# A change to a kernel

A Trainium2 kernel in Tile. Each change is traced through the code before it is run; then its result is given, and at the end why.

## The inputs

From the reference program:

~~~python
kernel_name = 'mk_conv_seq_d2_conv_nchw192_8c7def'
~~~

The reference program's inputs, by name, type and shape:

~~~text
x: float32 [16, 192, 56, 56]
L0_conv_norm1_g: float32 [192]
L0_conv_norm1_b: float32 [192]
L0_conv_qkv_w: float32 [192, 576]
L0_conv_qkv_b: float32 [576]
L0_conv_proj_w: float32 [192, 192]
L0_conv_proj_b: float32 [192]
L0_conv_rel_bias: float32 [169, 6]
L0_conv_norm2_g: float32 [192]
L0_conv_norm2_b: float32 [192]
L0_conv_fc1_w: float32 [192, 768]
L0_conv_fc1_b: float32 [768]
L0_conv_fc2_w: float32 [768, 192]
L0_conv_fc2_b: float32 [192]
L1_conv_w1: float32 [48, 192]
L1_conv_gamma: float32 [48]
L1_conv_beta: float32 [48]
L1_conv_running_mean: float32 [48]
L1_conv_running_var: float32 [48]
L1_conv_w2: float32 [1728, 48]
L1_conv_b2: float32 [1728]
L1_conv_bias: float32 [192]
~~~

## The kernel

This version passes the check below. Parts that the changes do not touch are left out, as marked.

~~~python
from contextlib import ExitStack
import concourse.bass as bass
import concourse.tile as tile
from concourse import mybir
from concourse.masks import make_identity
from concourse._compat import with_exitstack
F32 = mybir.dt.float32
AF = mybir.ActivationFunctionType
ALU = mybir.AluOpType
AX = mybir.AxisListType
DIM, HEADS, HD = 192, 6, 32
G = 3
IMG = 56
NTOK = IMG * IMG
WS, SHIFT = 7, 3
NWIN = IMG // WS
N = WS * WS
UT = NWIN * N
PW = 64 + N
NU = 4
LR = NU * WS
HID = 4 * DIM
NFC = HID // 128
RED = DIM // 4
NTAP = 4
SCALE = HD ** -0.5
EPS = 1e-5
MASKED = -3.0e38
HT = UT // 2
TL = 32
QL = 25
class Keys(tuple):
    pass
def flat(keys):
    return [x for k in keys for x in (k if isinstance(k, Keys) else (k,))]
class Plan:
    def __init__(self):
        self.ops = []
        self.writer, self.readers = {}, {}
    def add(self, eng, dur, fn, reads=(), writes=(), lag=0.0, slack=60.0, by=None):
        i = len(self.ops)
        deps = set()
        reads, writes = flat(reads), flat(writes)
        for k in reads:
            if k in self.writer:
                deps.add(self.writer[k])
        for k in writes:
            if k in self.writer:
                deps.add(self.writer[k])
            deps.update(self.readers.get(k, ()))
        for k in reads:
            self.readers.setdefault(k, []).append(i)
        for k in writes:
            self.writer[k] = i
            self.readers[k] = []
        deps.discard(i)
        self.ops.append((eng, dur, fn, sorted(deps), lag, slack, by))
    def order(self):
# ... lines 59 to 76 left out
        after = [[] for _ in range(n)]
# ... lines 78 to 85 left out
        at = 0
# ... lines 87 to 91 left out
        while done < n:
            best = None
            for e in engines:
                if e == "PE":
                    if at == len(pe) or pe[at] not in waiting[e]:
                        continue
                    i = pe[at]
# ... lines 99 to 151 left out
):
    nc = tc.nc
    B = x.shape[0]
    S = B * NU
    ctx.enter_context(nc.allow_non_contiguous_dma(reason="parameters, once"))
    const = ctx.enter_context(tc.tile_pool(name="const", bufs=1))
    dram = ctx.enter_context(tc.tile_pool(name="dram", bufs=1, space=bass.MemoryType.DRAM))
    rsd = [dram.tile([8, HT], F32, tag=f"rsd{i}", name=f"rsd{i}") for i in range(2)]
    relrows = dram.tile([N, N * HEADS], F32, tag="relrows", name="relrows")
    psp = ctx.enter_context(tc.tile_pool(name="psp", bufs=1, space=bass.MemoryType.PSUM))
    def sb(name, *shape):
        return const.tile(list(shape), F32, tag=name, name=name)
    ps = [psp.tile([128, 2, 512], F32, tag=f"ps{i}", name=f"ps{i}") for i in range(4)]
    plan = Plan()
    add = plan.add
    taken = [0]
    def bank():
        i = taken[0] % 4
        taken[0] += 1
        return ps[i], Keys((("ps", i, 0), ("ps", i, 1)))
    xt = [sb(f"x{i}", 128, G, LR + 1, IMG) for i in range(3)]
    yt = [sb(f"y{i}", 128, LR // 2, IMG) for i in range(2)]
# ... lines 174 to 181 left out
    xs1 = sb("xs1", 128, G, UT)
# ... lines 183 to 186 left out
    kbd = sb("kbd", 128, 2, NWIN, 2, N)
# ... lines 188 to 192 left out
    vb = sb("vb", 128, 2, 8, G, TL)
    o1 = sb("o1", 128, 2, NWIN, N)
    o2 = sb("o2", 128, 2, NWIN // 2, N)
# ... lines 196 to 199 left out
    m2 = sb("m2", 128, HT)
# ... lines 201 to 235 left out
    def P(j):
        return slice(64 * j, 64 * j + 64)
    def X(s):
        b, u = divmod(s, NU)
        return [("x", b % 3, u, i) for i in range(3)]
    def rows(s):
        b, u = divmod(s, NU)
        return xt[b % 3][:, :, 1 + WS * u : 1 + WS * u + WS, :]
    def load(s, by=None, lag=8.0):
        b, u = divmod(s, NU)
        t = xt[b % 3]
# ... lines 247 to 251 left out
        else:
            parts += [(1, 0, IMG - first, first), (1, IMG - first, WS, 0)]
        for h, lo, hi, at in parts:
            def go(h=h, lo=lo, hi=hi, at=at):
                nc.sync.dma_start(
                    t[P(h), :, 1 + WS * u + lo : 1 + WS * u + hi, :],
                    xv[:, :, at : at + hi - lo, :],
                )
            add("SP", 0.2 * (hi - lo), go, writes=[("x", b % 3, u, h) if lo == 0 else ("x", b % 3, u, 2)], lag=lag, by=by)
    def statistics(n, s):
        xv = rows(s).rearrange("p g r c -> p g (r c)")
# ... lines 263 to 269 left out
        for k, src, keys in ((0, xv, X(s)), (1, sq, ["sq"])):
            f = fold[:, n, k]
            def go(src=src, f=f):
                nc.gpsimd.tensor_tensor(f, src[:, 0], src[:, 1], ALU.add)
            def go2(src=src, f=f):
                nc.gpsimd.tensor_tensor(f, f, src[:, 2], ALU.add)
            add("POOL", 1.0, go, keys, [("f", n, k)])
            add("POOL", 1.0, go2, keys + [("f", n, k)], [("f", n, k)])
    def deviations(norms):
        p, pk = bank()
        lanes = slice(64 * norms[0], 64 * norms[-1] + 64)
        def product():
            for k in range(2):
                for n in norms:
                    for h in range(2):
                        c = 64 * n + 32 * h
                        nc.tensor.matmul(
                            p[c : c + 32, k, 0:HT],
                            blk,
                            fold[:, n, k, h * HT : (h + 1) * HT],
                            start=True,
                            stop=True,
                            tile_position=(0, c),
                        )
        keys = [("f", n, k) for n in norms for k in range(2)]
        add("PE", 0.33 * len(norms), product, keys + ["blk"], [pk])
        add(
            "ACT",
            0.4,
            lambda: nc.scalar.activation(m2[lanes], p[lanes, 0, 0:HT], AF.Square),
            [pk],
            ["m2"],
        )
        add(
            "DVE",
            0.36,
            lambda: nc.vector.tensor_tensor(
                m2[lanes], p[lanes, 1, 0:HT], m2[lanes], ALU.subtract
            ),
            [pk, "m2"],
            ["m2"],
        )
        add(
            "ACT",
            0.45,
            lambda: nc.scalar.activation(m2[lanes], m2[lanes], AF.Ln, bias=eps_t[lanes]),
            ["m2", "eps", "table"],
            ["m2"],
        )
        add(
            "ACT",
            0.4,
            lambda: nc.scalar.activation(rs[lanes], m2[lanes], AF.Exp, scale=-0.5),
            ["m2", "table"],
            ["rs"],
        )
# ... lines 326 to 328 left out
        def away():
            lo, hi = 4 * norms[0], 4 * norms[-1] + 4
            nc.sync.dma_start(d[lo:hi], rs[lanes][::16])
        add("SP", 0.65, away, ["rs"], [dk], lag=4.5)
        dv = d.rearrange("(k a) t -> a k t", a=2)
        ks = slice(2 * norms[0], 2 * norms[-1] + 2)
        for ab in range(2):
            def go(ab=ab):
                src = dv[ab, ks].rearrange("(o k) t -> o k t", o=1)
                dst = rb[P(ab)].rearrange("p n (h t) -> p (n h) t", h=2)
                nc.sync.dma_start(dst[:, ks], src.broadcast_to([64, src.shape[1], HT]))
            add("SP", 0.65, go, [dk], [("rb", n, ab) for n in norms], lag=4.0)
    def full_deviations():
        p, pk = bank()
        def product():
            for k in range(2):
                nc.tensor.matmul(p[:, k, 0:UT], full, fold[:, 0, k], start=True, stop=True)
# ... lines 346 to 371 left out
    def RB(n):
        return [("rb", n, ab) for ab in range(2)]
    def scaled1(s):
# ... lines 375 to 380 left out
            def go(g=g):
                nc.gpsimd.tensor_tensor(
                    d[:, g, 0 : nf * N].rearrange("p (w r c) -> p w r c", r=WS, c=WS),
                    xv[:, g, :, cs].rearrange("p r (w c) -> p w r c", c=WS),
                    rv[:, :, cs].rearrange("p r (w c) -> p w r c", c=WS),
                    ALU.mult,
                )
# ... lines 388 to 390 left out
        for lo, hi, at in ((0, WS - SHIFT, IMG - WS + SHIFT), (WS - SHIFT, WS, 0)):
            def go(lo=lo, hi=hi, at=at):
                nc.gpsimd.tensor_tensor(
                    last[:, :, :, lo:hi],
                    xv[:, :, :, at : at + hi - lo],
                    rg[:, :, :, at : at + hi - lo].broadcast_to([128, G, WS, hi - lo]),
                    ALU.mult,
                )
            add("POOL", 0.35, go, X(s) + RB(0), [("xs1", "w", lo)])
    def XS1(s):
        return [("xs1", g) for g in range(G)] + [
            ("xs1", "w", 0),
            ("xs1", "w", WS - SHIFT),
        ]
    def scaled2(s):
        xv = rows(s).rearrange("p g r c -> p g (r c)")
        for g in range(G):
            def go(g=g):
                nc.gpsimd.tensor_tensor(xs2[:, g], xv[:, g], rb[:, 1], ALU.mult)
            add("POOL", 1.05, go, X(s) + RB(1), [("xs2", g)])
    def lhs_qk(ab, g, i):
        return wqkv[P(ab), g, i * 128 : (i + 1) * 128]
    def queries_keys(s, parts):
        d = xs1
        for i in parts:
            p, pk = bank()
            def product(i=i, p=p):
                for g in range(G):
                    for ab in range(2):
                        nc.tensor.matmul(
                            p[:, ab, 0:UT],
                            lhs_qk(ab, g, i),
                            d[P(ab), g, 0:UT],
                            start=(g == 0),
                            stop=(g == G - 1),
                            tile_position=(64 * ab, 0),
                        )
            add("PE", 1.98, product, XS1(s) + ["wqkv"], [pk])
            if i == 0:
                for h, lo, hi in ((0, 0, QL), (1, QL, N)):
                    def go(p=p, h=h, lo=lo, hi=hi):
                        nc.scalar.activation(
                            q128[:, :, :, h, 0 : hi - lo],
                            p[:, :, 0:UT].rearrange("p a (w t) -> p a w t", t=N)[:, :, :, lo:hi],
                            AF.Identity,
                            bias=qbs[:, 0:1],
                            scale=SCALE,
                        )
                    add("ACT", 0.6, go, [pk, "qb", "qpad"], [("q128", h)])
            elif i == 1:
                for h in range(2):
                    def go(p=p, h=h):
                        nc.vector.tensor_scalar(
                            kbd[:, :, :, h, :],
                            p[:, :, 0:UT].rearrange("p a (w t) -> p a w t", t=N),
                            bq[:, 1:2],
                            mask2[:, h : h + 1],
                            ALU.add,
                            ALU.mult,
                        )
                    add("DVE", 1.0, go, [pk, "qb", "mask2"], [("kbd", h)])
            else:
                for ab in range(2):
                    for h, lo, hi in ((0, 0, QL), (1, QL, N)):
                        def go(p=p, ab=ab, h=h, lo=lo, hi=hi):
                            nc.scalar.activation(
                                q2[P(ab), :, h, 0 : hi - lo],
                                p[0:64, ab, 0:UT].rearrange("p (w t) -> p w t", t=N)[:, :, lo:hi],
                                AF.Identity,
                                bias=qbs[0:64, 1:2],
                                scale=SCALE,
                            )
                        add("ACT", 0.4, go, [pk, "qb", "qpad"], [("q2", ab, h)])
                for h in range(2):
                    def go(p=p, h=h):
                        nc.scalar.activation(
                            kbd2[0:64, :, h, :],
                            p[64:128, 0, 0:UT].rearrange("p (w t) -> p w t", t=N),
                            AF.Identity,
                            bias=km[64:128, h : h + 1],
                            scale=mask2[64:128, h : h + 1],
                        )
                    add("ACT", 0.71, go, [pk, "qb", "mask2"], [("kbd2", 0, h)])
                    def go(p=p, h=h):
                        nc.vector.tensor_scalar(
                            kbd2[64:128, :, h, :],
                            p[64:128, 1, 0:UT].rearrange("p (w t) -> p w t", t=N),
                            bq[64:128, 2:3],
                            mask2[64:128, h : h + 1],
                            ALU.add,
                            ALU.mult,
                        )
                    add("DVE", 0.58, go, [pk, "qb", "mask2"], [("kbd2", 1, h)])
    def scores(s):
        last = s % NU == NU - 1
        for j in range(3):
            p, pk = bank()
            def product(j=j, p=p):
                for w in range(NWIN):
                    for i in range(2):
                        if j < 2:
                            a, k = q128[P(i), j, w], kbd[P(i), j, w]
                        else:
                            a, k = q2[P(i), w], kbd2[P(i), w]
                        at = (w // 2) * 2 * N
                        nc.tensor.matmul(
                            p[P(w % 2), i, at : at + 2 * N],
                            a.rearrange("p b c -> p (b c)"),
                            k.rearrange("p h t -> p (h t)"),
                            start=True,
                            stop=True,
                            tile_position=(64 * i, 64 * (w % 2)),
                        )
            if j < 2:
                keys = [("q128", 0), ("q128", 1), ("kbd", 0), ("kbd", 1)]
            else:
                keys = [("q2", ab, h) for ab in range(2) for h in range(2)]
                keys += [("kbd2", ab, h) for ab in range(2) for h in range(2)]
            add("PE", 0.75, product, keys, [pk])
            e = e_t[j]
            ev = e[:, 0 : 16 * N].rearrange("p (k t) -> p k t", t=N)
            def biased(j=j, p=p, ev=ev):
                if j < 2:
                    rel = bt1[:, int(last and j == 1)]
                    rel = rel.rearrange("p i w h t -> p i (w h) t")
                else:
                    rel = bt2[:, 0 : 1 + last].rearrange("p i w h t -> p i (w h) t")
                    if not last:
                        rel = rel.broadcast_to([128, 2, 8, N])
                nc.vector.tensor_tensor(
                    ev.rearrange("p (i k) t -> p i k t", i=2),
                    p[:, :, 0:UT].rearrange("p i (k t) -> p i k t", t=N),
                    rel,
                    ALU.add,
                )
            add("DVE", 0.98, biased, [pk, "bt"], [("e", j)])
            def most(j=j, ev=ev):
                nc.vector.tensor_reduce(top[j], ev, AX.X, ALU.max)
            add("DVE", 0.98, most, [("e", j)], [("top", j)])
            def less(j=j, ev=ev):
                nc.gpsimd.tensor_tensor(
                    ev, ev, top[j].broadcast_to([128, 16, N]), ALU.subtract
                )
            add("POOL", 1.9, less, [("top", j)], [("e", j)])
            def power(j=j, ev=ev):
                nc.scalar.activation(ev, ev, AF.Exp)
            add("ACT", 0.85, power, ["table"], [("e", j)])
            def total(j=j, ev=ev):
                nc.vector.tensor_reduce(tot[j], ev, AX.X, ALU.add)
                nc.vector.reciprocal(tot[j], tot[j])
            add("DVE", 1.25, total, [("e", j)], [("tot", j)])
            def share(j=j, ev=ev):
                nc.gpsimd.tensor_tensor(ev, ev, tot[j].broadcast_to([128, 16, N]), ALU.mult)
            add("POOL", 1.9, share, [("tot", j)], [("e", j)])
    def turn_shares():
        for j in range(3):
            for kb in range(2):
                def turn(kb=kb, j=j):
                    src = e_t[j][:, kb * TL : kb * TL + 16 * N]
                    src = src.rearrange("p (k t) -> p k t", t=N)[:, :, 0:TL]
                    nc.vector.transpose(tt[:, kb, 16 * j : 16 * j + 16], src)
                add("DVE", 0.7, turn, [("e", j), "epad"], [("t", j, kb)])
        def send(name, kb, to, of, qb):
            add(
                "SP",
                0.65,
                lambda: nc.sync.dma_start(pt[to, qb], tt[of, kb]),
                [("t", j, kb) for j in range(3)] + ["ptz"],
                [("pt", name, kb, qb)],
                lag=7.0,
            )
        for kb, n in ((0, TL), (1, 16)):
            for w in range(2):
                for qb in range(2):
                    to, of = 64 * w + TL * kb, 64 * w + TL * qb
                    send(w, kb, slice(to, to + n), slice(of, of + n), qb)
        for qb in range(2):
            send(2, 1, slice(N - 1, 128, 64), slice(TL * qb + 16, 128, 64), qb)
    def PTK():
        return [("pt", i, kb, qb) for kb in range(2) for i in range(2 + kb) for qb in range(2)]
    def values(s):
        cut = kbd.rearrange("p a w h t -> p (a w h t)")[:, 0 : 2 * 8 * G * TL]
        cut = cut.rearrange("p (b w g t) -> p b w g t", b=2, g=G, t=TL)
        ck = [("kbd", 0), ("kbd", 1)]
        xw = xs1.rearrange("p g (w i t) -> p g w i t", i=2, t=N)
        for m in range(G):
            p, pk = bank()
            def product(m=m, p=p):
                for g in range(G):
                    for wh in range(2):
                        for ab in range(2):
                            nc.tensor.matmul(
                                p[P(wh), ab, 0 : 4 * N],
                                wqkv[P(ab), g, 2 * DIM + 64 * m : 2 * DIM + 64 * m + 64],
                                xw[P(ab), g, :, wh],
                                start=(g == 0),
                                stop=(g == G - 1),
                                tile_position=(64 * ab, 64 * wh),
                            )
            add("PE", 0.99, product, XS1(s) + ["wqkv"], [pk])
            for b, n in ((0, TL), (1, N - TL)):
                def keep(m=m, p=p, b=b, n=n):
                    src = p[:, :, 0 : 4 * N].rearrange("p a (w t) -> p a w t", t=N)
                    dst = cut[:, b, :, m, 0:n].rearrange("p (a w) t -> p a w t", a=2)
                    nc.scalar.copy(dst, src[:, :, :, TL * b : TL * b + n])
                add("ACT", 0.45 if b == 0 else 0.36, keep, [pk], ck if m == 0 and b == 0 else [("cut", m, b)])
        done = [("cut", m, b) for m in range(G) for b in range(2)] + ck
        flat_ = "p w g t -> p (w g t)"
        for wh in range(2):
            for i in range(2):
                for b in range(2):
                    def go(wh=wh, i=i, b=b):
                        of, to = 64 * wh + TL * i, 64 * wh + TL * b
                        nc.sync.dma_start(
                            vb[to : to + TL, i].rearrange(flat_),
                            cut[of : of + TL, b].rearrange(flat_),
                        )
                    add("SP", 0.65, go, done, [("vb", wh, i, b)], lag=4.0)
    def turn_values():
        for i in range(2):
            def turn(i=i):
                dst = v.rearrange("p a w (g i c) -> p (a w g) i c", g=G, i=2)[:, :, i]
                nc.vector.transpose(dst, vb[:, i].rearrange("p w g t -> p (w g) t"))
            add("DVE", 1.05, turn, [("vb", wh, i, b) for wh in range(2) for b in range(2)], [("v", i)])
    def weighted(s):
        banks = [bank() for _ in range(3)]
        def product(j):
            p = banks[j][0]
            for t in range(4):
                for h in range(2):
                    for w in range(2):
                        if j < 2:
                            ab, pair, lane = j, t, 64 * h
                            slot, head = 16 * j + h * 8 + pair * 2, 2 * h
                        else:
                            ab, pair, lane = t // 2, 2 * h + t % 2, 64 * h
                            slot, head = 32 + ab * 8 + pair * 2, 4
                        shares = pt[64 * w : 64 * w + N, :, slot : slot + 2, 0:QL]
                        nc.tensor.matmul(
                            p[lane : lane + 64, w, t * 128 : t * 128 + 4 * QL],
                            v[64 * w : 64 * w + N, ab, pair, head * HD : (head + 2) * HD],
                            shares.rearrange("p q k c -> p k q c"),
                            start=True,
                            stop=True,
                            tile_position=(64 * w, lane),
                        )
        for j in range(3):
            p, k = banks[j]
            add(
                "PE",
                0.7,
                lambda j=j: product(j),
                PTK() + [("v", i) for i in range(2)] + ["ptz"],
                [k],
            )
            for i in range(4):
                lanes = slice(TL * i, TL * i + TL)
                at = (i % 2) * 2 * QL
                src = p[lanes].rearrange("p w (t c) -> p w t c", c=128)[:, :, :, at : at + N]
                if j < 2:
                    dst = o1[lanes, j].rearrange("p (t w) c -> p w t c", w=2)
                else:
                    dst = o2[lanes].rearrange("p a (t w) c -> p w (a t) c", w=2)
                if j != 1:
                    add("ACT", 0.5, lambda dst=dst, src=src: nc.scalar.copy(dst, src), [k], [("o", j, i)])
                else:
                    add("DVE", 0.56, lambda dst=dst, src=src: nc.vector.tensor_copy(dst, src), [k], [("o", j, i)])
    def biased_rows(s):
        xv = rows(s).rearrange("p g r c -> p g (r c)")
        for m in range(G):
            add(
                "ACT",
                0.53,
                lambda m=m: nc.scalar.activation(
                    xv[:, m], xv[:, m], AF.Identity, bias=pbt[:, m : m + 1]
                ),
                ["pbt"],
                X(s),
            )
    def projection(s):
        pf, kf = bank()
        pq, kq = bank()
        o1k = [("o", j, i) for j in range(2) for i in range(4)]
        o2k = [("o", 2, i) for i in range(4)]
        flat_ = "p n t -> p (n t)"
        def narrow():
            for m in range(G):
                for ab in range(2):
                    for i, p in ((0, pf), (1, pq)):
                        nc.tensor.matmul(
                            p[P(ab), m // 2, (m % 2) * HT : (m % 2) * HT + HT],
                            wp2[P(i), m * 64 : (m + 1) * 64],
                            o2[P(i), ab].rearrange(flat_),
                            start=False,
                            stop=True,
                            tile_position=(64 * i, 64 * ab),
                            skip_group_check=True,
                        )
        def broad():
            for i, p in ((0, pf), (1, pq)):
                for m in range(G):
                    for ab in range(2):
                        nc.tensor.matmul(
                            p[P(ab), m // 2, (m % 2) * HT : (m % 2) * HT + HT],
                            wp4[:, m * 64 : (m + 1) * 64],
                            o1[:, ab, 4 * i : 4 * i + 4].rearrange(flat_),
                            start=(m % 2 == 0),
                            stop=False,
                            tile_position=(0, 64 * ab),
                            skip_group_check=True,
                        )
# ... lines 702 to 704 left out
        xv = rows(s)
        nw = NWIN // 2
        for p, k, w, at, n, c0, nc_, dur in (
            (pf, kf, 0, SHIFT, nw, 0, WS, 0.37),
            (pq, kq, 0, SHIFT + nw * WS, nw - 1, 0, WS, 0.33),
            (pq, kq, nw - 1, IMG - WS + SHIFT, 1, 0, WS - SHIFT, 0.18),
            (pq, kq, nw - 1, 0, 1, WS - SHIFT, SHIFT, 0.18),
        ):
            for m in range(G):
                def go(p=p, w=w, at=at, n=n, c0=c0, nc_=nc_, m=m):
                    src = p[:, m // 2, (m % 2) * HT : (m % 2) * HT + HT]
                    src = src.rearrange("p (w r c) -> p r w c", r=WS, c=WS)
                    src = src[:, :, w : w + n, c0 : c0 + nc_]
                    xs = xv[:, m, :, at : at + n * nc_].rearrange("p r (w c) -> p r w c", c=nc_)
                    nc.vector.tensor_tensor(xs, src, xs, ALU.add)
                add("DVE", dur, go, [k], X(s))
    def first_layer(s):
        for f in range(NFC):
            p, pk = bank()
            def product(f=f, p=p):
                for g in range(G):
                    for ab in range(2):
                        nc.tensor.matmul(
                            p[:, ab, 0:UT],
                            wf1[P(ab), g, f * 128 : (f + 1) * 128],
                            xs2[P(ab), g],
                            start=(g == 0),
                            stop=(g == G - 1),
                            tile_position=(64 * ab, 0),
                        )
            add("PE", 1.98, product, [("xs2", g) for g in range(G)] + ["wf1"], [pk])
            def go(f=f, p=p):
                nc.scalar.activation(
                    hid[:, f], p[:, :, 0:UT], AF.Gelu, bias=b1f[:, f : f + 1]
                )
# ... lines 740 to 745 left out
            def ends(p=p, g=g):
                nc.vector.scalar_tensor_tensor(
                    xv[:, g],
                    p[:, 0, 0:UT],
                    vecs[:, 5, g : g + 1],
                    xv[:, g],
                    ALU.add,
                    ALU.add,
                    accum_out=sums[b % 2][:, g, u : u + 1],
                )
            for f in range(NFC):
                def product(p=p, g=g, f=f):
                    for ab in range(2):
                        nc.tensor.matmul(
                            p[P(ab), 0, 0:UT],
                            wf2[:, f, g * 64 : (g + 1) * 64],
                            hid[:, f, ab],
                            start=(f == 0),
                            stop=(f == NFC - 1),
                            tile_position=(0, 64 * ab),
                        )
# ... lines 767 to 771 left out
    def mean(b):
        add(
            "DVE",
            0.2,
            lambda: nc.vector.tensor_reduce(pooled, sums[b % 2], AX.X, ALU.add),
            [("sums", b % 2)],
            ["pooled"],
        )
# ... lines 780 to 792 left out
        add("DVE", 1.3, lambda: nc.vector.tensor_reduce(xsum, xv, AX.X, ALU.add), X(s), ["xsum"])
        def go():
            nc.vector.tensor_reduce(pooled, sums[b % 2][:, :, 0 : NU - 1], AX.X, ALU.add)
            nc.vector.tensor_tensor(pooled, pooled, xsum, ALU.add)
            nc.vector.scalar_tensor_tensor(
                pooled, vecs[:, 5], float(UT), pooled, ALU.mult, ALU.add
            )
        add("DVE", 0.5, go, [("sums", b % 2), "xsum", "vecs"], ["pooled"])
        yield
        p, pk = bank()
        def product():
            for g in range(G):
                for f in range(NFC):
                    nc.tensor.matmul(
                        p[0:64, 0, g : g + 1],
                        wf2[:, f, g * 64 : (g + 1) * 64],
                        hsum[:, f : f + 1],
                        start=(f == 0),
                        stop=(f == NFC - 1),
                        tile_position=(0, 0),
                    )
# ... lines 814 to 822 left out
        p, pk = bank()
        def product():
            for g in range(G):
                for ab in range(2):
                    nc.tensor.matmul(
                        p[P(ab), 0, 0:RED],
                        pooled[:, g : g + 1].broadcast_to([128, 64]),
                        w1t[:, g],
                        start=(g == 0),
                        stop=(g == G - 1),
                        tile_position=(0, 64 * ab),
                    )
        add("PE", 0.3, product, ["pooled", "w1t"], [pk])
        def scale():
            nc.vector.tensor_tensor(trow, p[:, 0, 0:RED], bns, ALU.mult)
            nc.vector.tensor_tensor(trow, trow, bnb, ALU.add)
            nc.vector.scalar_tensor_tensor(
                prod,
                trow.rearrange("p (o r) -> p o r", o=1).broadcast_to([128, G * NTAP, RED]),
                0.0,
                w2r.rearrange("p g t r -> p (g t) r"),
                ALU.max,
                ALU.mult,
            )
        add("DVE", 1.2, scale, [pk, "bn", "w2r"], ["sq", "trow"])
        w = wt[b % 2].rearrange("p g t -> p (g t)")
        def fin():
            nc.vector.tensor_reduce(
                w.rearrange("p (k o) -> p k o", o=1), prod, AX.X, ALU.add
            )
            nc.vector.tensor_tensor(w, w, b2t.rearrange("p g t -> p (g t)"), ALU.add)
        add("DVE", 0.9, fin, ["sq", "b2t"], [("wt", b % 2)])
    def halos(b, gs=slice(0, G)):
        sl = b % 3
        t = xt[sl]
        for to, of, row in ((0, 1, LR), (1, 0, LR)):
            def go(to=to, of=of, row=row):
                nc.sync.dma_start(t[P(to), gs, 0, :], t[P(of), gs, row, :])
            add(
                "SP",
                0.65,
                go,
                X(b * NU + NU - 1) if b < B - 1 else [("fin", gs.stop - 1)],
                [("halo", sl, to, g) for g in range(G)[gs]],
                lag=2.5,
            )
    def first_row(b, g, y, yk):
        r = IMG - SHIFT - LR - LR // 2
        add(
            "ACT",
            0.35,
            lambda: nc.scalar.activation(
                y[64:128, r], zero[64:128], AF.Identity, bias=vecs[64:128, 6, g : g + 1]
            ),
            ["vecs", "zero"],
            [yk],
            slack=50.0 if b == B - 1 else 60.0,
        )
    def stores(b, hf, g, y, yk, eng, lag):
        nr = LR // 2
        parts = [(0, 0, nr, SHIFT + nr * hf)]
        first = SHIFT + LR + nr * hf
        n = min(nr, IMG - first)
        parts.append((1, 0, n, first))
        if n < nr:
            parts.append((1, n, nr, 0))
        ch = slice(g * 64, g * 64 + 64)
        q = nc.sync if eng == "SP" else nc.scalar
        for h, lo, hi, at in parts:
            def go(h=h, lo=lo, hi=hi, at=at):
                q.dma_start(out[b, ch, at : at + hi - lo, :], y[P(h), lo:hi])
            add(eng, 0.65, go, [yk], [], lag=lag)
    def conv_product(b, i, unit, uk, room, dk):
        hf, g = pieces[i]
        nr = LR // 2
        src = xt[b % 3][:, g]
        w = wt[b % 2]
        y = hid[:, i].rearrange("p a (r c) -> p (a r) c", c=IMG)
        yk = ("hid", i)
        diag = room.rearrange("p (t c) -> p t c", c=128)
        for t in range(NTAP):
            add(
                "POOL",
                0.35,
                lambda t=t: nc.gpsimd.tensor_scalar(
                    diag[:, t], unit, w[:, g, t : t + 1], None, ALU.mult
                ),
                uk + [("wt", b % 2)],
                dk if t == 0 else [("diag", g, t)],
            )
        p, pk = bank()
        def product():
            for j in range(2):
                o = p[:, j, 0:UT].rearrange("p (r c) -> p r c", c=IMG)
                r0 = nr * hf + j * WS
                prev, same = src[:, r0 : r0 + WS], src[:, r0 + 1 : r0 + 1 + WS]
                for k, (t, dst, s_) in enumerate(
                    (
                        (1, o, prev),
                        (0, o[:, :, 1:], prev[:, :, : IMG - 1]),
                        (2, o[:, :, : IMG - 1], prev[:, :, 1:]),
                        (3, o[:, :, 1:], same[:, :, : IMG - 1]),
                    )
                ):
                    nc.tensor.matmul(
                        dst, diag[:, t], s_, start=(k == 0), stop=(k == NTAP - 1),
                        skip_group_check=True,
                    )
# ... lines 931 to 934 left out
        add(
# ... lines 936 to 943 left out
            [pk, "vecs"],
            [yk],
        )
        if hf == 1:
            first_row(b, g, y, yk)
            r = IMG - SHIFT - LR - nr
            add(
# ... lines 951 to 965 left out
    def conv(b, i, room=()):
# ... lines 967 to 969 left out
        y, yk = yt[yi], ("y", yi)
# ... lines 971 to 994 left out
        for t, dst, s_ in (
            (0, y[:, :, 1:], prev[:, :, : IMG - 1]),
            (2, y[:, :, : IMG - 1], prev[:, :, 1:]),
            (3, y[:, :, 1:], same[:, :, : IMG - 1]),
        ):
            if t == 3 and hf == 1:
                first_row(b, g, y, yk)
            def go(t=t, dst=dst, s_=s_):
                nc.vector.scalar_tensor_tensor(
                    dst, s_, w[:, g, t : t + 1], dst, ALU.mult, ALU.add
                )
# ... lines 1006 to 1010 left out
            def go(t=t, part=part, s_=s_):
                nc.scalar.activation(part, s_, AF.Copy, scale=w[:, g, t : t + 1])
            add("ACT", 1.05, go, keys, part_keys)
            def go(part=part, dst=dst):
                nc.gpsimd.tensor_tensor(dst, dst, part, ALU.add)
            add("POOL", 2.1, go, part_keys, [yk])
        stores(b, hf, g, y, yk, "SP", 4.0 if b == B - 1 else 12.0)
    def table(name):
        add("ACT", 1.3, lambda: nc.scalar.preload_act_table_set(name), [], ["table"])
    def dup(dst, src, keys, q="SP", dur=0.65, by=None):
        eng = nc.sync if q == "SP" else nc.scalar
        for j in range(2):
            add(q, dur, lambda j=j: eng.dma_start(dst(P(j)), src), [], [k + (j,) for k in keys], lag=4.0, by=by)
    def W(ks):
        return [k + (j,) for k in ks for j in range(2)]
    def parameters_first():
        add("DVE", 0.1, lambda: nc.vector.memset(eps_t, EPS), [], ["eps"])
        def blocks():
            nc.vector.memset(blk, 0.0)
            nc.vector.memset(blk[0:64, 0:16], 1.0 / DIM)
            nc.vector.memset(blk[64:128, 16:32], 1.0 / DIM)
            nc.vector.memset(full, 0.0)
            for j in range(2):
                nc.vector.memset(full[P(j), P(j)], 1.0 / DIM)
        add("DVE", 0.3, blocks, [], ["blk"])
        table("natural_log_exp_and_others")
    def small_loads():
        for i, src in enumerate((norm1_g, norm1_b, norm2_g, norm2_b, proj_b, fc2_b, conv_bias)):
# ... lines 1039 to 1043 left out
            )
        def col(dst, src):
            return lambda: nc.scalar.dma_start(dst, src.rearrange("(p o) -> p o", o=1))
        for k, (dst, lo, n) in enumerate(
            (
                (qkb[:, 0:1], 0, 128),
# ... lines 1050 to 1055 left out
        ):
            add("ACT", 0.65, col(dst, qkv_b[lo : lo + n]), [], [("qkbl", k)], lag=3.0)
        add(
            "ACT",
# ... lines 1060 to 1062 left out
            ["f1b"],
            lag=3.0,
        )
    def masks():
        def go():
            nc.vector.memset(mask2, 0.0)
            for i in range(4):
                nc.vector.memset(mask2[i * TL : (i + 1) * TL, i % 2 : i % 2 + 1], 1.0)
        add("DVE", 0.5, go, [], ["mask2"])
        def go():
            nc.gpsimd.memset(q128, 0.0)
            nc.gpsimd.memset(q2, 0.0)
        add("POOL", 1.5, go, [], ["qpad"])
        def go():
            for t in e_t:
                nc.gpsimd.memset(t[:, 16 * N :], 0.0)
        add("POOL", 0.3, go, [], ["epad"])
        def go():
            nc.gpsimd.memset(pt, 0.0)
        add("POOL", 3.0, go, [], ["ptz"])
        add("POOL", 0.2, lambda: nc.gpsimd.memset(zero, 0.0), [], ["zero"])
    def load_qkv():
        wv = qkv_w.rearrange("(g p) n -> p g n", p=64)
        for i, (to, lo, n) in enumerate(
            (
                (0, 0, 128),
                (128, DIM, 128),
                (256, 128, 64),
                (320, DIM + 128, 64),
                (384, 2 * DIM, DIM),
            )
        ):
            dup(
                lambda p, to=to, n=n: wqkv[p, :, to : to + n],
                wv[:, :, lo : lo + n],
                [("wqkvl", i)],
# ... lines 1099 to 1101 left out
    def load_fc1():
        wv = fc1_w.rearrange("(g p) n -> p g n", p=64)
        for g in range(G):
            dup(lambda p, g=g: wf1[p, g], wv[:, g], [("wf1l", g)], dur=1.0)
    def load_proj():
        add("SP", 0.65, lambda: nc.sync.dma_start(wp4, proj_w[0:128, :]), [], [("wpl", 2)], lag=4.0)
        dup(lambda p: wp2[p], proj_w[128:DIM, :], [("wpl",)])
    def load_fc2():
        wv = fc2_w.rearrange("(f p) n -> p f n", p=128)
        for i in range(3):
            fs = slice(2 * i, 2 * i + 2)
            add(
                "SP",
                1.0,
                lambda fs=fs: nc.sync.dma_start(wf2[:, fs], wv[:, fs]),
                [],
                [("wf2", i)],
                lag=5.0,
            )
    def scaled_g():
        for n in range(2):
            add(
                "DVE",
                0.15,
                lambda n=n: nc.vector.tensor_scalar(
                    gs[:, n], vecs[:, 2 * n], 1.0 / DIM, None, ALU.mult
                ),
                W([("vec", 2 * n)]),
                [("gs", n)],
            )
    def fold_weights(n, w, raw, done, widths, chunks):
        p, pk = bank()
# ... lines 1134 to 1166 left out
        def centre(g, i):
            lo = sum(widths[:i])
            wd = widths[i]
            nc.vector.scalar_tensor_tensor(
                w[:, g, lo : lo + wd],
                w[:, g, lo : lo + wd],
                vecs[:, 2 * n, g : g + 1],
                pm[:, i, 0:wd],
                ALU.mult,
                ALU.subtract,
            )
# ... lines 1178 to 1191 left out
        p, pk = fold_weights(0, wqkv, [("wqkvl", i) for i in range(5)], "wqkv", (2 * DIM, DIM), chunks)
        kb = [("qkbl", k) for k in range(6)]
        def biases():
            nc.vector.tensor_tensor(bq, p[:, 0, 0:3], qkb, ALU.add)
            nc.vector.tensor_scalar(qbs[:, 0:1], bq[:, 0:1], SCALE, None, ALU.mult)
            nc.vector.tensor_scalar(qbs[0:64, 1:2], bq[0:64, 2:3], SCALE, None, ALU.mult)
            nc.vector.tensor_tensor(
                km[64:128], mask2[64:128], bq[64:128, 2:3].broadcast_to([64, 2]), ALU.mult
            )
            nc.vector.tensor_tensor(bv[:, 0:1], p[:, 0, 3:4], bv[:, 0:1], ALU.add)
            nc.vector.tensor_tensor(bv[0:64, 1:2], p[0:64, 0, 4:5], bv[0:64, 1:2], ALU.add)
        add("DVE", 1.0, biases, [pk, "mask2"] + kb, ["qb", "bv"])
    def fold_proj():
        p, pk = bank()
        def go():
            for m in range(G):
                for ab in range(2):
                    o = p[P(ab), 0, m : m + 1]
                    cols = slice(m * 64, m * 64 + 64)
                    nc.tensor.matmul(
                        o, wp4[:, cols], bv[:, 0:1], start=True, stop=False,
                        tile_position=(0, 64 * ab), skip_group_check=True,
                    )
                    nc.tensor.matmul(
                        o, wp2[0:64, cols], bv[0:64, 1:2], start=False, stop=True,
                        tile_position=(0, 64 * ab), skip_group_check=True,
                    )
# ... lines 1219 to 1228 left out
        p, pk = fold_weights(1, wf1, [("wf1l", g) for g in range(G)], "wf1", (2 * DIM, 2 * DIM), chunks)
# ... lines 1230 to 1243 left out
    def biases_of_positions():
        def zeros():
            nc.gpsimd.memset(rel_r, 0.0)
            nc.gpsimd.memset(mask_t, 0.0)
# ... lines 1248 to 1263 left out
            def go(yq=yq):
                nc.sync.dma_start(
                    relrows[yq * WS : yq * WS + WS].rearrange("b (y t) -> b y t", y=WS),
                    bass.AP(
                        rel_bias.tensor,
                        yq * side * HEADS,
                        [[HEADS, WS], [side * HEADS, WS], [1, WS * HEADS]],
                    ),
                )
# ... lines 1273 to 1276 left out
                def go(w=w, i=i, lo=lo, n=n):
                    to = 64 * w + TL * i
                    nc.sync.dma_start(
                        rel_r[to : to + n].rearrange("p k h -> p (k h)"), relrows[lo : lo + n]
                    )
# ... lines 1282 to 1285 left out
        for r in range(2):
            for hp in range(3):
                for e, lo, hi in ((0, 0, 3), (1, 3, 4)):
                    def go(r=r, hp=hp, e=e, lo=lo, hi=hi):
                        n = hi - lo
                        dst = bt1[:, r, hp, lo:hi] if hp < 2 else bt2[:, r, lo:hi]
                        a = rel[:, 2 * hp : 2 * hp + 2, :].rearrange("p (o h) k -> p o h k", o=1)
                        m = mask_t[:, r, e, :].rearrange("p (o h k) -> p o h k", o=1, h=1)
                        nc.vector.tensor_tensor(
                            dst,
                            a.broadcast_to([128, n, 2, N]),
                            m.broadcast_to([128, n, 2, N]),
                            ALU.add,
                        )
# ... lines 1300 to 1343 left out
        p, pk = bank()
        add("POOL", 1.0, lambda: make_identity(nc, ident), [], ["ident"])
        def go():
            for g in range(G):
                nc.tensor.transpose(
                    p[:, 0, g * RED : (g + 1) * RED],
                    w1n[:, g].rearrange("p j c -> p (j c)"),
                    ident[:RED, :RED],
                )
# ... lines 1353 to 1362 left out
        def go():
            nc.scalar.activation(bns, bnr[:, 3], AF.Ln, bias=eps_t)
            nc.scalar.activation(bns, bns, AF.Exp, scale=-0.5)
        add("ACT", 0.7, go, [("bnl", 3), "eps", "table", ("hid", 4)], ["bns0"])
        def go():
            nc.vector.tensor_tensor(bns, bns, bnr[:, 0], ALU.mult)
            nc.vector.tensor_tensor(bnb, bnr[:, 2], bns, ALU.mult)
            nc.vector.tensor_tensor(bnb, bnr[:, 1], bnb, ALU.subtract)
# ... lines 1371 to 1379 left out
    def has(s):
        return 0 <= s < S
# ... lines 1382 to 1481 left out
_INS = [
# ... lines 1483 to 1505 left out
_OUTS = [((16, DIM, IMG, IMG), "float32")]
def _window_masks():
    import numpy as np
    late = np.arange(WS) >= WS - SHIFT
    ys, xs = np.repeat(late, WS), np.tile(late, WS)
# ... lines 1511 to 1521 left out
def kernel(**inputs):
# ... lines 1523 to 1529 left out
    for name, value in [(n, inputs[n]) for n in _INS] + [("win_mask", _window_masks())]:
        a = _np.ascontiguousarray(value)
        arrays[f"in_{name}_dram"] = a
        args.append(
            nc.dram_tensor(
# ... lines 1535 to 1537 left out
    for i, (shape, dtype) in enumerate(_OUTS):
        dt = _mybir.dt.from_np(_np.dtype(dtype))
        args.append(nc.dram_tensor(f"out_{i}_dram", shape, dt, kind="ExternalOutput").ap())
# ... lines 1541 to 1545 left out
~~~

## The check

Each version is built for the chip and then run in the instruction-level simulator with its race detector on. The run must end, and the outputs must be finite and agree with the reference within bounds. A version can fail by a data race, a semaphore race, a deadlock, NaN or inf, wrong values, a read of memory that it has not written, or a refusal by the build. The simulator fills memory that was never written with NaN and refuses most reads of bytes that still belong to an earlier tile. Tile gives a tile its slot at its first write; tiles of one tag take their slots in the order in which the code first writes them, while other ready work may be reordered; a deadlock over slots is found when the kernel is built.

## Change 1, to the kernel above

~~~diff
--- before.py
+++ after.py
@@ -307,7 +307,7 @@
                 m2[lanes], p[lanes, 1, 0:HT], m2[lanes], ALU.subtract
             ),
             [pk, "m2"],
-            ["m2"],
+            ["m2", "variance"],
         )
         add(
             "ACT",
@@ -486,20 +486,20 @@
         for j in range(3):
             p, pk = bank()
             def product(j=j, p=p):
-                for w in range(NWIN):
+                for w in (0, 4, 1, 5, 2, 6, 3, 7):
                     for i in range(2):
                         if j < 2:
                             a, k = q128[P(i), j, w], kbd[P(i), j, w]
                         else:
                             a, k = q2[P(i), w], kbd2[P(i), w]
-                        at = (w // 2) * 2 * N
+                        at = (w % 4) * 2 * N
                         nc.tensor.matmul(
-                            p[P(w % 2), i, at : at + 2 * N],
+                            p[P(w // 4), i, at : at + 2 * N],
                             a.rearrange("p b c -> p (b c)"),
                             k.rearrange("p h t -> p (h t)"),
                             start=True,
                             stop=True,
-                            tile_position=(64 * i, 64 * (w % 2)),
+                            tile_position=(64 * i, 64 * (w // 4)),
                         )
             if j < 2:
                 keys = [("q128", 0), ("q128", 1), ("kbd", 0), ("kbd", 1)]
@@ -523,7 +523,7 @@
                     rel,
                     ALU.add,
                 )
-            add("DVE", 0.98, biased, [pk, "bt"], [("e", j)])
+            add("DVE", 0.98, biased, [pk, "bt"] + ["variance"] * (j == 0), [("e", j)])
             def most(j=j, ev=ev):
                 nc.vector.tensor_reduce(top[j], ev, AX.X, ALU.max)
             add("DVE", 0.98, most, [("e", j)], [("top", j)])
@@ -569,10 +569,14 @@
     def PTK():
         return [("pt", i, kb, qb) for kb in range(2) for i in range(2 + kb) for qb in range(2)]
     def values(s):
-        cut = kbd.rearrange("p a w h t -> p (a w h t)")[:, 0 : 2 * 8 * G * TL]
-        cut = cut.rearrange("p (b w g t) -> p b w g t", b=2, g=G, t=TL)
-        ck = [("kbd", 0), ("kbd", 1)]
-        xw = xs1.rearrange("p g (w i t) -> p g w i t", i=2, t=N)
+        n = 8 * G * TL
+        if s < 3:
+            cut = [y.rearrange("p r c -> p (r c)")[:, 0:n] for y in yt]
+            ck = [("y", 0), ("y", 1)]
+        else:
+            cut = kbd.rearrange("p a w h t -> p (a w h t)")
+            cut = [cut[:, b * n : (b + 1) * n] for b in range(2)]
+            ck = [("kbd", 0), ("kbd", 1)]
         for m in range(G):
             p, pk = bank()
             def product(m=m, p=p):
@@ -582,7 +586,7 @@
                             nc.tensor.matmul(
                                 p[P(wh), ab, 0 : 4 * N],
                                 wqkv[P(ab), g, 2 * DIM + 64 * m : 2 * DIM + 64 * m + 64],
-                                xw[P(ab), g, :, wh],
+                                xs1[P(ab), g, wh * 4 * N : (wh + 1) * 4 * N],
                                 start=(g == 0),
                                 stop=(g == G - 1),
                                 tile_position=(64 * ab, 64 * wh),
@@ -591,7 +595,8 @@
             for b, n in ((0, TL), (1, N - TL)):
                 def keep(m=m, p=p, b=b, n=n):
                     src = p[:, :, 0 : 4 * N].rearrange("p a (w t) -> p a w t", t=N)
-                    dst = cut[:, b, :, m, 0:n].rearrange("p (a w) t -> p a w t", a=2)
+                    dst = cut[b].rearrange("p (a w g t) -> p a w g t", a=2, g=G, t=TL)
+                    dst = dst[:, :, :, m, 0:n]
                     nc.scalar.copy(dst, src[:, :, :, TL * b : TL * b + n])
                 add("ACT", 0.45 if b == 0 else 0.36, keep, [pk], ck if m == 0 and b == 0 else [("cut", m, b)])
         done = [("cut", m, b) for m in range(G) for b in range(2)] + ck
@@ -602,8 +607,7 @@
                     def go(wh=wh, i=i, b=b):
                         of, to = 64 * wh + TL * i, 64 * wh + TL * b
                         nc.sync.dma_start(
-                            vb[to : to + TL, i].rearrange(flat_),
-                            cut[of : of + TL, b].rearrange(flat_),
+                            vb[to : to + TL, i].rearrange(flat_), cut[b][of : of + TL]
                         )
                     add("SP", 0.65, go, done, [("vb", wh, i, b)], lag=4.0)
     def turn_values():
@@ -623,7 +627,7 @@
                             ab, pair, lane = j, t, 64 * h
                             slot, head = 16 * j + h * 8 + pair * 2, 2 * h
                         else:
-                            ab, pair, lane = t // 2, 2 * h + t % 2, 64 * h
+                            ab, pair, lane = w ^ h, t, 64 * h
                             slot, head = 32 + ab * 8 + pair * 2, 4
                         shares = pt[64 * w : 64 * w + N, :, slot : slot + 2, 0:QL]
                         nc.tensor.matmul(
@@ -648,9 +652,9 @@
                 at = (i % 2) * 2 * QL
                 src = p[lanes].rearrange("p w (t c) -> p w t c", c=128)[:, :, :, at : at + N]
                 if j < 2:
-                    dst = o1[lanes, j].rearrange("p (t w) c -> p w t c", w=2)
+                    dst = o1[lanes, j].rearrange("p (w t) c -> p w t c", w=2)
                 else:
-                    dst = o2[lanes].rearrange("p a (t w) c -> p w (a t) c", w=2)
+                    dst = o2[lanes]
                 if j != 1:
                     add("ACT", 0.5, lambda dst=dst, src=src: nc.scalar.copy(dst, src), [k], [("o", j, i)])
                 else:
@@ -675,12 +679,13 @@
         flat_ = "p n t -> p (n t)"
         def narrow():
             for m in range(G):
-                for ab in range(2):
-                    for i, p in ((0, pf), (1, pq)):
+                for i in range(2):
+                    for w, p in ((0, pf), (1, pq)):
+                        ab = w ^ i
                         nc.tensor.matmul(
                             p[P(ab), m // 2, (m % 2) * HT : (m % 2) * HT + HT],
                             wp2[P(i), m * 64 : (m + 1) * 64],
-                            o2[P(i), ab].rearrange(flat_),
+                            o2[P(i), w].rearrange(flat_),
                             start=False,
                             stop=True,
                             tile_position=(64 * i, 64 * ab),
@@ -887,11 +892,12 @@
         if n < nr:
             parts.append((1, n, nr, 0))
         ch = slice(g * 64, g * 64 + 64)
-        q = nc.sync if eng == "SP" else nc.scalar
         for h, lo, hi, at in parts:
-            def go(h=h, lo=lo, hi=hi, at=at):
+            to = eng if b < B - 1 else ("SP", "ACT")[h]
+            q = nc.sync if to == "SP" else nc.scalar
+            def go(q=q, h=h, lo=lo, hi=hi, at=at):
                 q.dma_start(out[b, ch, at : at + hi - lo, :], y[P(h), lo:hi])
-            add(eng, 0.65, go, [yk], [], lag=lag)
+            add(to, 0.65, go, [yk], [], lag=lag)
     def conv_product(b, i, unit, uk, room, dk):
         hf, g = pieces[i]
         nr = LR // 2
@@ -1077,6 +1083,7 @@
             for t in e_t:
                 nc.gpsimd.memset(t[:, 16 * N :], 0.0)
         add("POOL", 0.3, go, [], ["epad"])
+        add("POOL", 0.6, lambda: nc.gpsimd.memset(yt[1], 0.0), [], [("y", 1)])
         def go():
             nc.gpsimd.memset(pt, 0.0)
         add("POOL", 3.0, go, [], ["ptz"])
~~~

### Trace

1. The diff, hunk by hunk.
 - deviations: the subtract also writes key "variance".
 - scores: window w goes to partition half w//4 and column slot w%4, where it was w%2 and w//2. The tile position follows.
 - biased, j == 0: reads "variance".
 - values: staging is `cut`, a list of two [128, 768] views, on yt[0] and yt[1] for s < 3 and on kbd otherwise. The moving operand is a contiguous xs1 slice, and keep and the vb DMAs are reindexed.
 - weighted: j = 2 uses `ab, pair, lane = w ^ h, t, 64 * h`. The o1 and o2 evacuation layouts change.
 - projection, narrow: loops over i and w with ab = w ^ i.
 - stores: for the last image the queue is chosen by half h.
 - masks: a Pool memset of yt[1] under ("y", 1).

2. "variance" is a planner key only. `add` collects deps from `self.writer` and `self.readers`, which hold earlier indices, so each edge runs backwards and no cycle can form. With no earlier writer, biased gets no edge. A later subtract waits for biased as its reader. Nothing here removes an edge, so this closes.

3. scores: w = 0 gives half 0, at = 0; w = 4 gives half 1, at = 0; w = 3 gives half 0, at = 294; w = 7 gives half 1, at = 294, ending at 392 of 512. All eight (half, slot) places are hit once per i. The row tile is 64*i and the bank is i, so the two row tiles stay in separate banks.

4. Does the bias still fit? `bt1[:, r, hp, lo:hi]` splits slots 0:3 (e = 0) from slot 3 (e = 1). Formerly slot 3 held windows 6 and 7; now it holds 3 and 7. Window 7, the one that wraps over the edge, stays in half 1, slot 3. Window 3 takes window 6's place and window 6 goes to slot 2, and all of these are interior. Under r the row mask is per slot e and half, and interior windows are alike. How mask_t is filled is partly left out, but the only special column keeps its place.

5. values against that mapping: half wh takes `xs1[P(ab), g, wh * 4 * N : (wh + 1) * 4 * N]`, which is columns 0:196 or 196:392 of UT = 392, that is windows 4wh..4wh+3. So v[64*wh.., ab, pair] is window 4*wh + pair, the window scored in half wh, slot pair. Banks are ab with row tile ab. Consistent.

6. Staging size: n = 8*3*32 = 768. yt holds 14*56 = 784 per partition, so it fits. kbd holds 2*8*2*49 = 1568, and two pieces end at 1536. The name n is reused by the keep loop, but `cut` is an eager list built before that. The view (a w g t) = 2*4*3*32 = 768; sliced at m and 0:n it is p a w t, matching src. The DMA sides are [32, 768] each, since vb[.., i] has 8*3*32 elements.

7. Could the vb DMA read unwritten bytes? keep with b = 0 writes t 0:32 for every m, so yt[0][0:768] is full. With b = 1 it writes t 0:17; t 17:32 of yt[1] comes from the new memset of the whole tile. Columns 768:784 are not read. After s = 3 the gap holds old kbd data, which was finite before as well. Values from t >= 17 turn into rows past N of each half, and weighted reads v[64*w : 64*w + N].

8. Could the memset be emitted after a keep and erase it? keep (0, 0) writes ck, so it depends on the memset through ("y", 1). keep (0, 1) names only ("cut", 0, 1), with no such edge. However, it reads pk of the values product, and PE operations are issued in the order of `pe`, behind queries_keys and scores of the same unit. Those scores wait for q128, which reads "qpad", from another Pool memset added just before this one. The memset itself has no inputs beyond earlier users of ("y", 1). The body of `order` is partly left out, so this is not proved by an edge, but a no-input 0.6 operation falling behind the whole first attention unit has no printed cause.

9. Reuse of yt: the DMAs read ("y", 0) and ("y", 1), and conv's writes under ("y", yi) therefore follow them. For units 1 and 2, ck again orders keep (0, 0), and each ("cut", m, b) waits for the previous DMAs as readers of `done`. At s = 3 the staging moves to kbd; its keeps follow the values product, which PE issues after the scores product that read kbd. The next kbd write waits for the DMAs as readers of ("kbd", h). Any parameter scratch that shares yt is in left-out lines.

10. weighted, j = 2: (w, h) = (0,0) gives ab 0, (0,1) ab 1, (1,0) ab 1, (1,1) ab 0. Slot = 32 + 8ab + 2t, so t = 3, ab = 1 reads 46:48 of 48. Output is in lanes 64h, bank w, row tile 64w, one bank per row tile. Evacuation: src is [32, 2, 4, 49] and `o2[lanes]` is [32, 2, 4, 49], so o2[P(h), w, t] is image half w ^ h, window 4w + t. All four (ab, w) pairs appear once. For j < 2, "(w t)" with w = 2 puts window 4w + t at its own index in o1.

11. narrow: o2[P(i), w] holds ab = w ^ i and goes to P(ab) of pf for w = 0 and of pq for w = 1. broad sends o1 windows 0:4 to pf and 4:8 to pq, with ab at P(ab). Both agree, and the later adds read pf and pq as windows 0..3 and 4..7. Both operands start at 64*i, the output at 64*ab, as tile_position says.

12. Does narrow make two row tiles collide? Before, row tile 0 wrote only pf and row tile 1 only pq. Now for each m, pf P(0) comes from row 0 and pf P(1) from row 64, in one bank; pq is the mirror. The Trainium skill's PSUM page reports a measured collision of row tiles in one bank × quadrant, while quoting the vendor's wording as the whole bank. Here P(0) is quadrants 0 and 1, P(1) is quadrants 2 and 3, and each bank × quadrant sees one row tile throughout narrow. By the measured rule it is clean; by the quoted wording it remains a risk.

13. Accumulation: broad with start on m = 0 and m = 2 clears bank × quadrants of P(ab), m = 1 overwrites cleared columns, and narrow with start=False adds. The new order of narrow touches each target once after broad, so sums hold.

14. stores: `q=q` is bound per part, h is 0 or 1, and both queues are HWDGE issuers. Parts write disjoint rows of out and read y, and the planner engine matches the queue. The memset is a legal Pool write to SBUF, and no tile grows or is added.

15. Weighing: the window remap is carried consistently through scores, bias, values, weighted, evacuation and projection. The riskiest new access is the DMA from yt[1]'s gap, closed by `nc.gpsimd.memset(yt[1], 0.0)`. What remains is the shared bank in narrow, split by quadrant, and the missing edge of step 8. A pass is expected.

Verdict before the run: it passes the check (chance of passing: 77 in 100).

### Result

The version passed the check. It also gave the right result on a Trainium2 chip.

## Why change 1 passed

A near version read memory that it had not written, or went out of bounds:

~~~text
RuntimeError: Attempt to read data for sbuf tensor y1_74 (id: 10) accessed memory that's partially uninitialized
~~~

From that version to this one:

~~~diff
--- before.py
+++ after.py
@@ -1084,4 +1084,5 @@
                 nc.gpsimd.memset(t[:, 16 * N :], 0.0)
         add("POOL", 0.3, go, [], ["epad"])
+        add("POOL", 0.6, lambda: nc.gpsimd.memset(yt[1], 0.0), [], [("y", 1)])
         def go():
             nc.gpsimd.memset(pt, 0.0)
~~~

The likeliest break is the staging moved onto `yt` for `s < 3`. The keep with b = 1 copies `N - TL` = 17 of the 32 columns per group. Columns 17 to 31 of each of the 24 window-group blocks of `yt[1]`, 360 elements per partition, are therefore not written by it. The DMA, however, reads all of `cut[b][of : of + TL]`, 768 columns. The added `nc.gpsimd.memset(yt[1], 0.0)` fills the gap.

The near version differs only by that memset, and its message names `y1_74`, "partially uninitialized". The reader is likely the b = 1 `vb` DMA. `yt[0]` needs no fill, since b = 0 writes 0:32 for every m.

The gap data only reaches rows 49 to 63 of each half of `v`, and `weighted` reads `64 * w : 64 * w + N`. The simulator's refusal of unwritten bytes, shown in the message, therefore decides.

The key ("y", 1) puts the memset before the first DMA, because `done` includes `ck`. It also precedes keep (0, 0). The b = 1 keeps, which write `yt[1]`, do not name ("y", 1), so that the memset does not erase them rests on the order in which the plan emits them. The window remap agrees through scores, values, weighted and projection.

The trace in hindsight. Step 7 decided it: it found the 17:32 gap and the memset that fills it. The near run confirms this.

Step 8 is false where it calls the "qpad" fill "another Pool memset added just before this one": the "epad" memset stands between them. Step 8 also rested on the left-out part of `order`, as it said. The passing result shows that the memset came early enough in this build.

Step 12 left open two row tiles in one bank on different quadrants. The check passed, and the chip run gave the right result. Those are single results and not a general rule. Step 4 partly rested on the left-out fill of `mask_t`, and step 9 on any left-out scratch use of `yt`. The correct values agree with both.

To carry over. When a staging area moves to another tile, compare the columns written by the partial copies with the columns read by the whole-block DMA. Check that a fill of the gap shares a planner key with that reader, and what orders it before the partial copies.
